# A change to a kernel

A Trainium2 kernel in Tile. Each change is traced through the code before it is run; then its result is given, and at the end why.

## The inputs

From the reference program:

~~~python
kernel_name = 'mk_adj_resnorm_d2_adj_512_0dd8aa'
def setup_inputs(seed: int = 0):
    np.random.seed(seed)
    _w = jnp.asarray
    def _rec_inputs():
        import jax
        import jax.numpy as jnp
        _gk = jax.random.key(seed)
        x = -0.0005207 + 1.001 * jax.random.normal(jax.random.fold_in(_gk, 1), (4096, 512), jnp.float32)
        _a = jax.random.bernoulli(jax.random.fold_in(_gk, 2), 0.00390625, (4096, 4096))
        _a = jnp.logical_or(_a, jnp.swapaxes(_a, -1, -2))
        _a = jnp.logical_or(_a, jnp.eye(4096, dtype=bool))
        _af = _a.astype(jnp.float32)
        adj = _af
        return x, adj
    x, adj = _rec_inputs()
    def _L0_gnn_setup():
        import jax, jax.numpy as jnp
        import numpy as np
        N, F, FH, H = (4096, 512, 64, 8)
        ALPHA = 0.2
        key = jax.random.key(seed)
        ks = jax.random.split(key, 6)
        X = jax.random.normal(ks[0], (N, F), dtype=jnp.float32)
        A = (jax.random.uniform(ks[1], (N, N)) < 0.02).astype(jnp.float32)
        glorot_w = (2.0 / (F + FH)) ** 0.5
        glorot_a = (2.0 / (FH + 1)) ** 0.5
        W = jax.random.normal(ks[2], (H, F, FH), dtype=jnp.float32) * glorot_w
        a_self = jax.random.normal(ks[3], (H, FH), dtype=jnp.float32) * glorot_a
        a_neigh = jax.random.normal(ks[4], (H, FH), dtype=jnp.float32) * glorot_a
        b = jnp.zeros((H, FH), dtype=jnp.float32)
        return {'X': X, 'A': A, 'W': W, 'a_self': a_self, 'a_neigh': a_neigh, 'b': b}
    _L0_gnn_all = _L0_gnn_setup()
    _L0_gnn_in = {k: v for k, v in _L0_gnn_all.items() if k in ('W', 'a_self', 'a_neigh', 'b', )}
    del _L0_gnn_all
    def _L1_gnn_setup():
        import jax, jax.numpy as jnp
        import numpy as np
        N = 4096
        DIM_IN = 512
        DIM_Q = 512
        DIM_K = 512
        N_GRAPHS = 32
        key = jax.random.key(seed)
        ks = jax.random.split(key, 9)
        x = jax.random.normal(ks[0], (N, DIM_IN), dtype=jnp.float32)
        b = jax.random.normal(ks[1], (N, N), dtype=jnp.float32)
        edge_encoding = jax.random.normal(ks[2], (N, N), dtype=jnp.float32)
        ptr = jnp.arange(N_GRAPHS + 1, dtype=jnp.int64) * (N // N_GRAPHS)
        s_in = 1.0 / np.sqrt(DIM_IN)
        Wq = jax.random.normal(ks[3], (DIM_Q, DIM_IN), dtype=jnp.float32) * s_in
        bq = jnp.zeros((DIM_Q,), dtype=jnp.float32)
        Wk = jax.random.normal(ks[4], (DIM_K, DIM_IN), dtype=jnp.float32) * s_in
        bk = jnp.zeros((DIM_K,), dtype=jnp.float32)
        Wv = jax.random.normal(ks[5], (DIM_K, DIM_IN), dtype=jnp.float32) * s_in
        bv = jnp.zeros((DIM_K,), dtype=jnp.float32)
        return {'x': x, 'b': b, 'edge_encoding': edge_encoding, 'ptr': ptr, 'Wq': Wq, 'bq': bq, 'Wk': Wk, 'bk': bk, 'Wv': Wv, 'bv': bv}
    _L1_gnn_all = _L1_gnn_setup()
    _L1_gnn_in = {k: v for k, v in _L1_gnn_all.items() if k in ('ptr', 'Wq', 'bq', 'Wk', 'bk', 'Wv', 'bv', )}
    del _L1_gnn_all
    return {
        "x": x,
        "adj": adj,
        "L0_gnn_W": _L0_gnn_in["W"],
        "L0_gnn_a_self": _L0_gnn_in["a_self"],
        "L0_gnn_a_neigh": _L0_gnn_in["a_neigh"],
        "L0_gnn_b": _L0_gnn_in["b"],
        "L1_gnn_ptr": _L1_gnn_in["ptr"],
        "L1_gnn_Wq": _L1_gnn_in["Wq"],
        "L1_gnn_bq": _L1_gnn_in["bq"],
        "L1_gnn_Wk": _L1_gnn_in["Wk"],
        "L1_gnn_bk": _L1_gnn_in["bk"],
        "L1_gnn_Wv": _L1_gnn_in["Wv"],
        "L1_gnn_bv": _L1_gnn_in["bv"],
    }
~~~

## The kernel

This version passes the check below. Parts that the changes do not touch are left out, as marked.

~~~python
import math
from contextlib import ExitStack
import concourse.bass as bass
import concourse.tile as tile
from concourse import mybir
from concourse.bass import ts
from concourse.masks import make_identity
from concourse._compat import with_exitstack
F32 = mybir.dt.float32
BF16 = mybir.dt.bfloat16
I32 = mybir.dt.int32
AF = mybir.ActivationFunctionType
OP = mybir.AluOpType
AX = mybir.AxisListType
PSUM = bass.MemoryType.PSUM
DRAM = bass.MemoryType.DRAM
P = 128
ALPHA = 0.2
EPS = 1e-5
OFF_MASK = -1000000.0
LOWEST = -3.4e38
def row_bcast(v, n):
    return bass.AP(tensor=v.tensor, offset=v.offset, ap=[[0, P], [1, n]])
# ... lines 24 to 41 left out
):
    nc = tc.nc
    N, F = x.shape
    H, _, FH = W.shape
    NT = N // P
    FC = F // P
    NPTR = ptr.shape[0]
    G = 4
    GF = G * FH
    NG = H // G
    HALF = N // 2
    scale = 1.0 / float(F) ** 0.5
    const = ctx.enter_context(tc.tile_pool(name="const", bufs=1))
    small = ctx.enter_context(tc.tile_pool(name="small", bufs=4))
    dram = ctx.enter_context(tc.tile_pool(name="dram", bufs=1, space=DRAM))
    h_d = dram.tile([N, GF * (NG - 1)], F32, name="h_d")
    x1_d = dram.tile([N, F], F32, name="x1_d")
    qT_d = dram.tile([F, N], F32, name="qT_d")
    ident = const.tile([P, P], F32, name="ident")
    make_identity(nc, ident)
    neg_half = const.tile([P, 1], F32, name="neg_half")
    nc.gpsimd.memset(neg_half, -0.5)
    def layernorm(dst, src):
        stats = small.tile([P, 6], F32, name="stats")
        nc.vector.bn_stats(stats, src)
        mv = small.tile([P, 2], F32, name="mv")
        nc.vector.bn_aggr(mv, stats)
        ve = small.tile([P, 1], F32, name="ve")
        nc.gpsimd.tensor_scalar_add(ve, mv[:, 1:2], EPS)
        rstd = small.tile([P, 1], F32, name="rstd")
        nc.gpsimd.tensor_tensor(rstd, ve, neg_half, OP.pow)
        nc.vector.tensor_scalar(dst, src, mv[:, 0:1], rstd, op0=OP.subtract, op1=OP.mult)
    def evacuate(i, dst, src):
        if i % 4 == 3:
            nc.vector.tensor_copy(dst, src)
        else:
            nc.scalar.copy(dst, src)
    gcol = const.tile([P, NT], F32, name="gcol")
    with tc.tile_pool(name="ids", bufs=1) as ids:
        p_i = ids.tile([P, NPTR], I32, name="p_i")
        nc.sync.dma_start(p_i, row_bcast(ptr, NPTR))
        p_f = ids.tile([P, NPTR], F32, name="p_f")
        nc.vector.tensor_copy(p_f, p_i)
        n_i = ids.tile([P, NT], I32, name="n_i")
        nc.gpsimd.iota(n_i, pattern=[[P, NT]], base=0, channel_multiplier=1)
        n_f = ids.tile([P, NT], F32, name="n_f")
# ... lines 88 to 93 left out
    with tc.tile_pool(name="head", bufs=1) as head, tc.tile_pool(
        name="xin", bufs=2
    ) as xin, tc.tile_pool(name="arow", bufs=3) as arow, tc.tile_pool(
        name="work", bufs=3
    ) as work, tc.tile_pool(name="pt", bufs=3) as ptp, tc.tile_pool(
        name="ps_t", bufs=3, space=PSUM
    ) as ps_t, tc.tile_pool(name="ps_o", bufs=2, space=PSUM) as ps_o:
        for g in range(NG):
            h0 = g * G
            w_sb = head.tile([P, FC, G, FH], F32, name="w_sb")
# ... lines 104 to 108 left out
            for name, v in (("as_b", a_self), ("an_b", a_neigh), ("b_b", b)):
                vecs[name] = head.tile([P, G, FH], F32, name=name)
# ... lines 111 to 114 left out
            feats = head.tile([P, NT, G, FH], F32, name="feats")
            s_col = head.tile([P, NT, G], F32, name="s_col")
            s_col2 = head.tile([P, NT, G], F32, name="s_col2")
            t_row = head.tile([P, G, N], F32, name="t_row")
            for j in range(NT):
                xt = xin.tile([P, F], F32, name="xt")
                nc.sync.dma_start(xt, x[ts(j, P), :])
                pt = ps_t.tile([P, FC, P], F32, name="ps_tr")
                for c in range(FC):
                    nc.tensor.transpose(pt[:, c, :], xt[:, ts(c, P)], ident)
                xT = xin.tile([P, FC, P], F32, name="xT")
                nc.scalar.copy(xT, pt)
                pf = ps_o.tile([P, GF], F32, name="ps_acc")
# ... lines 128 to 136 left out
                prod = xin.tile([P, G, FH], F32, name="prod")
                nc.vector.tensor_mul(prod, feats[:, j], vecs["as_b"])
                nc.vector.tensor_reduce(s_col[:, j, :], prod, AX.X, OP.add)
                prod = xin.tile([P, G, FH], F32, name="prod")
                nc.vector.tensor_mul(prod, feats[:, j], vecs["an_b"])
                t_col = small.tile([P, G], F32, name="t_col")
                nc.vector.tensor_reduce(t_col, prod, AX.X, OP.add)
                pb = ps_t.tile([P, G, P], F32, name="ps_tr")
# ... lines 145 to 150 left out
            for i in range(NT):
                a_half = []
                for q in range(2):
                    a_q = arow.tile([P, HALF], F32, name="a_q")
# ... lines 155 to 157 left out
                if g == NG - 1:
                    xt = xin.tile([P, F], F32, name="xt")
                    nc.sync.dma_start(xt, x[ts(i, P), :])
                    hp = xin.tile([P, GF * (NG - 1)], F32, name="hp")
                    nc.sync.dma_start(hp, h_d[ts(i, P), :])
                sums = small.tile([P, G], F32, name="sums")
                acc = ps_o.tile([P, G, FH], F32, name="ps_acc")
                for h in range(G):
                    d = work.tile([P, N], F32, name="d")
                    mx = small.tile([P, 2], F32, name="mx")
# ... lines 168 to 179 left out
                    nm = small.tile([P, 1], F32, name="nm")
# ... lines 181 to 184 left out
                    for k in range(NT // 8):
                        pt = ps_t.tile([P, 8, P], F32, name="ps_tr")
                        for u in range(8):
                            nc.tensor.transpose(pt[:, u, :], d[:, ts(8 * k + u, P)], ident)
                        pT = ptp.tile([P, 8, P], F32, name="pT")
# ... lines 190 to 199 left out
                rs = small.tile([P, G], F32, name="rs")
                nc.vector.reciprocal(rs, sums)
                o = xin.tile([P, G, FH], F32, name="o")
# ... lines 203 to 217 left out
    keep = ctx.enter_context(tc.tile_pool(name="keep", bufs=1))
    kT = keep.tile([P, FC, N], F32, name="kT")
    v_sb = keep.tile([P, NT, F], F32, name="v_sb")
    grow = keep.tile([P, N], BF16, name="grow")
    with tc.tile_pool(name="wts", bufs=1) as wts, tc.tile_pool(
        name="prep", bufs=3
    ) as prep, tc.tile_pool(name="x1T", bufs=2) as x1Tp, tc.tile_pool(
        name="ps_p", bufs=3, space=PSUM
    ) as ps_p, tc.tile_pool(name="ps_m", bufs=4, space=PSUM) as ps_m:
        wT = {}
        for name, w in (("k", Wk), ("v", Wv), ("q", Wq)):
            wT[name] = wts.tile([P, FC, F], F32, name="wT_" + name)
            for c in range(FC):
                wn = prep.tile([P, F], F32, name="xn")
                nc.sync.dma_start(wn, w[ts(c, P), :])
                pw = ps_p.tile([P, FC, P], F32, name="ps_tr")
# ... lines 234 to 236 left out
        bk_c = wts.tile([P, FC], F32, name="bk_c")
        bq_c = wts.tile([P, FC], F32, name="bq_c")
# ... lines 239 to 241 left out
        bv_b = wts.tile([P, F], F32, name="bv_b")
        nc.sync.dma_start(bv_b, row_bcast(bv, F))
        for k in range(NT // 4):
            pg = ps_p.tile([P, 4, P], F32, name="ps_tr")
# ... lines 246 to 251 left out
        for blk in range(NT // 4):
            x1T = x1Tp.tile([P, FC, 4, P], F32, name="x1T")
            for u in range(4):
                xn = prep.tile([P, F], F32, name="xn")
                nc.sync.dma_start(xn, x1_d[ts(4 * blk + u, P), :])
                px = ps_p.tile([P, FC, P], F32, name="ps_tr")
# ... lines 258 to 260 left out
            for c in range(FC):
                pk = ps_m.tile([P, 4 * P], F32, name="ps_mm")
# ... lines 263 to 273 left out
            for c in range(FC):
                pq = ps_m.tile([P, 4 * P], F32, name="ps_mm")
# ... lines 276 to 283 left out
                qs = prep.tile([P, 4 * P], F32, name="qs")
# ... lines 285 to 288 left out
            for u in range(4):
                pv = ps_m.tile([P, F], F32, name="ps_mm")
# ... lines 291 to 299 left out
    CH = 1024
    NB = 512
    with tc.tile_pool(name="rows", bufs=2) as rows, tc.tile_pool(
        name="score", bufs=2
    ) as score, tc.tile_pool(name="pt1", bufs=2) as ptp, tc.tile_pool(
        name="ps_s", bufs=2, space=PSUM
    ) as ps_s, tc.tile_pool(name="ps_t1", bufs=2, space=PSUM) as ps_t, tc.tile_pool(
        name="ps_o1", bufs=2, space=PSUM
    ) as ps_o:
        for i in range(NT):
            gi = gcol[:, i : i + 1]
            qT = rows.tile([P, FC, P], F32, name="qT")
            nc.sync.dma_start(qT, qT_d[:, ts(i, P)].rearrange("(c p) n -> p c n", p=P))
            x1t = rows.tile([P, F], F32, name="x1t")
            nc.sync.dma_start(x1t, x1_d[ts(i, P), :])
            s = score.tile([P, N], F32, name="s")
            mx = small.tile([P, N // NB], F32, name="mx1")
            a_c = None
            for n in range(N // NB):
                r = (n * NB) % CH
                if r == 0:
                    a_c = rows.tile([P, CH], F32, name="a_c")
                    nc.sync.dma_start(a_c, adj[ts(i, P), n * NB : n * NB + CH])
                pq = ps_s.tile([P, NB], F32, name="ps_qk")
# ... lines 324 to 334 left out
                w = rows.tile([P, NB], F32, name="w")
# ... lines 336 to 344 left out
            nm = small.tile([P, 1], F32, name="nm1")
            nc.vector.tensor_reduce(nm, mx, AX.X, OP.max, negate=True)
            den = small.tile([P, 1], F32, name="den")
            nc.scalar.activation(s, s, AF.Exp, bias=nm, scale=1.0, accum_out=den)
            nc.vector.scalar_tensor_tensor(s, grow, gi, s, op0=OP.is_equal, op1=OP.mult)
            po = ps_o.tile([P, F], F32, name="ps_pv")
            for k in range(NT // 8):
                pt = ps_t.tile([P, 8, P], F32, name="ps_tr")
                for u in range(8):
                    nc.tensor.transpose(pt[:, u, :], s[:, ts(8 * k + u, P)], ident)
                pT = ptp.tile([P, 8, P], F32, name="pT1")
# ... lines 356 to 361 left out
            rd = small.tile([P, 1], F32, name="rd")
            nc.vector.reciprocal(rd, den)
            y = rows.tile([P, F], F32, name="y")
# ... lines 365 to 368 left out
def broadcast_rows(v, parts, n):
    return bass.AP(tensor=v.tensor, offset=v.offset, ap=[[0, parts], [1, n]])
# ... lines 371 to 389 left out
):
    nc = tc.nc
    N, F = x.shape
    H, _, FH = W.shape
    NT = N // P
    FC = F // P
    PR = H // 2
    FP = 2 * FH
    BIG = 2.0**70
    MORE = 6
    FP8 = mybir.dt.float8e4
    C = 1024
    CT = C // P
    NCH = N // C
    HB = C // 2
    CK = 1024
    NPTR = ptr.shape[0]
    scale = 1.0 / float(F) ** 0.5
    S_MAX = 30.0
    P_MAX = math.exp((1.0 - ALPHA) * S_MAX)
    ctx.enter_context(tc.manual_schedule(engines={mybir.EngineType.PE}))
    const = ctx.enter_context(tc.tile_pool(name="fconst", bufs=1))
    first_pass = ExitStack()
    early = first_pass.enter_context(tc.tile_pool(name="early", bufs=1, side="right"))
    small = ctx.enter_context(tc.tile_pool(name="fsmall", bufs=3))
    dram = ctx.enter_context(tc.tile_pool(name="fdram", bufs=1, space=DRAM))
    g_d = dram.tile([PR, NT // 4, P, 4 * FP], F32, name="g_d")
    f_d = dram.tile([PR, NT // 4, P, 4 * 2 * FP], F32, name="f_d")
    pu_d = dram.tile([2 * H, N], F32, name="pu_d")
    at_d = dram.tile([NCH, NT, P, C], F32, name="at_d")
    hs_d = dram.tile([N, FP * (PR - 1)], F32, name="hs_d")
    ident = const.tile([P, P], F32, name="ident_f")
    make_identity(nc, ident)
    NE = 3 * H
    neg_half = const.tile([P, 1], F32, name="neg_half_f")
    nc.gpsimd.memset(neg_half, -0.5)
    neg_half_4 = const.tile([P, 4], F32, name="neg_half_4")
    nc.gpsimd.memset(neg_half_4, -0.5)
    neg_quarter = const.tile([P, 1], F32, name="neg_quarter")
    nc.gpsimd.memset(neg_quarter, -0.25)
    pick_col = const.tile([P, 1], F32, name="pick_col")
# ... lines 431 to 433 left out
    ones_col = const.tile([P, 1], F32, name="ones_col")
    nc.gpsimd.memset(ones_col, 1.0)
    ident_b = const.tile([P, P], BF16, name="ident_b")
    nc.vector.tensor_copy(ident_b, ident)
    d_all = const.tile([P, NT, H], F32, name="d_all")
    pu_all = const.tile([P, NT, 2, H], F32, name="pu_all")
    p_all, u_all = pu_all[:, :, 0, :], pu_all[:, :, 1, :]
    n0 = const.tile([P, NT], F32, name="n0")
    nb_all = const.tile([P, NT, H], F32, name="nb_all")
    e_all = early.tile([P, NT, 2, H], F32, name="e_all")
    e_b = const.tile([P, NT, H, 6], BF16, name="e_b")
    e_p = early.tile([P, NT, 32], BF16, name="e_p")
    nc.vector.memset(e_p, 0.0)
    nc.vector.memset(e_p[:, :, NE : NE + 1], 1.0)
    z_all = const.tile([P, NT, H], F32, name="z_all")
    binp = const.tile([P, N * N // (P * CK)], F32, name="binp")
    S_col = const.tile([P, PR], F32, name="S_col")
    def layernorm(tiles):
        n = len(tiles)
        stats = small.tile([P, n, 6], F32, name="stats_f")
        mv = small.tile([P, n, 2], F32, name="mv_f")
# ... lines 455 to 457 left out
        rstd = small.tile([P, n], F32, name="rstd_f")
        nc.gpsimd.tensor_scalar_add(rstd, mv[:, :, 1], EPS)
        nc.gpsimd.tensor_tensor(rstd, rstd, neg_half_4[:, :n], OP.pow)
        def finish(pinned=False):
            for u, src in enumerate(tiles):
                ins = nc.vector.tensor_scalar(
                    src, src, mv[:, u, 0:1], rstd[:, u : u + 1], op0=OP.subtract, op1=OP.mult
                )
                if pinned:
                    tc.keep_in_program_order(ins)
        return finish
    gfp = ctx.enter_context(tc.tile_pool(name="gs", bufs=2))
    fsp = ctx.enter_context(tc.tile_pool(name="fs", bufs=2))
    atp = ctx.enter_context(tc.tile_pool(name="at", bufs=6))
    qp = ctx.enter_context(tc.tile_pool(name="q", bufs=6))
    sgp = ctx.enter_context(tc.tile_pool(name="marks", bufs=18))
    rowp = ctx.enter_context(tc.tile_pool(name="rows_f", bufs=2))
    urowp = ctx.enter_context(tc.tile_pool(name="urows", bufs=1))
    evp = ctx.enter_context(tc.tile_pool(name="ev", bufs=1))
    hp_ = ctx.enter_context(tc.tile_pool(name="hout", bufs=1))
    ckp = ctx.enter_context(tc.tile_pool(name="ck", bufs=2))
    ps0 = ctx.enter_context(tc.tile_pool(name="ps_misc", bufs=1, space=PSUM))
    banks = [ps0]
    def misc(shape, dtype=F32):
        banks.append(banks.pop(0))
        return banks[-1].tile(shape, dtype, name="ps_m")
    turns = {"at": 0, "q": 0}
    more = {}
    def ring(name, pool, n):
        if name not in more:
            return pool
        k = turns[name] % (n + more[name][1])
        turns[name] += 1
        return pool if k < n else more[name][0]
    def partial_sums(dst, wide, rhs):
        for c in range(FC):
            nc.tensor.matmul(
                dst[32 * c : 32 * c + 32], wide[:, c, :32], rhs[:, c], start=True, stop=True
            )
    def sums_to_columns(dst, part):
        for m in range(FC):
            nc.tensor.matmul(
                dst[:, m : m + 1], part[:, ts(m, P)], pick_col, start=True, stop=True
            )
    ats = {}
    a_bs = {}
    pools = {}
    pools["adj"] = first_pass.enter_context(tc.tile_pool(name="adjp", bufs=3, side="right"))
    def load_adjacency(c, j):
        a_b = pools["adj"].tile([P, CT, 4 * P], FP8, name="a_b8")
        a_bs[c, j] = a_b
        return nc.gpsimd.dma_start(
            a_b, adj[ts(c, C), j * P : (j + 4) * P].rearrange("(t p) n -> p t n", p=P)
        )
    with tc.tile_pool(name="setup1", bufs=1, side="right") as one, tc.tile_pool(
        name="setup2", bufs=2, side="right"
    ) as two, tc.tile_pool(name="xtp", bufs=4, side="right") as xtp, tc.tile_pool(
        name="setup_rows", bufs=1, side="right"
    ) as late, tc.tile_pool(name="staged", bufs=3, side="right") as staged, tc.tile_pool(
        name="ps_setup", bufs=3, space=PSUM
    ) as pss, tc.tile_pool(name="ps_feat", bufs=2, space=PSUM) as psf:
        NB = NT // 4
        xts, xTs, pu_js, rows = {}, {}, {}, {}
        def tile_j(x, u):
            return x.rearrange("p (q n k) -> p q n k", q=2, k=2)[:, u // 2, :, u % 2]
        def load_rows(k):
            xts[k] = []
            for u in range(4):
                xt = xtp.tile([P, F], F32, name="xt_f")
                queue = nc.scalar if k else nc.sync
                queue.dma_start(xt, x[ts(4 * k + u, P), :])
                xts[k].append(xt)
        load_rows(0)
        FW = FH + 2
        w_sb = one.tile([P, FC, H, FW], F32, name="w_sb_f")
# ... lines 533 to 536 left out
        a_b2 = staged.tile([P, PR, 2, 2, FP], F32R, name="fst").bitcast(F32)
# ... lines 538 to 544 left out
        b_row = one.tile([P, H * FH], F32, name="b_row")
        nc.sync.dma_start(b_row, broadcast_rows(b, P, H * FH))
        b_col = one.tile([P, PR], F32, name="b_col")
# ... lines 548 to 552 left out
        for c in range(FC):
            prod = qp.tile([P, C], F32, name="q").rearrange("p (k h o) -> p k h o", k=2, h=H)
# ... lines 555 to 557 left out
        powers = one.tile([P, 5, H], F32, name="powers")
        for i, v in enumerate((ALPHA, 1.0, ALPHA - 1.0, 1.0 - ALPHA, -ALPHA)):
            nc.vector.memset(powers[:, i, :], v)
        xs = one.tile([P, FC, NB], F32, name="xs")
        def turn_rows(k):
            xT = xTs[k] = two.tile([P, FC, 4, P], F32, name="xT_f")
            pts = {}
            order = [(u, c) for u in range(4) for c in range(FC)]
            for u, c in order if k == 0 else sorted(order, key=lambda x: x[1]):
                if u == 0:
                    last = k == 0 and c == FC - 1
                    pts[c] = misc([P, 4, P]) if last else pss.tile([P, 4, P], F32, name="ps_set")
# ... lines 570 to 575 left out
        def exponentials(k, u, sc):
            j = 4 * k + u
            if u == 0:
                pu_js[k] = two.tile([P, 4, 2, H], F32, name="pu_j")
            st = small.tile([P, 5, H], F32, name="st")
# ... lines 581 to 590 left out
        def parts_of_exponentials(k):
            blk = slice(4 * k, 4 * k + 4)
            nc.vector.tensor_scalar_mul(
                nb_all[:, blk, :], d_all[:, blk, :], -BIG * (1.0 + 2.0**-23)
            )
            eb = e_b[:, blk]
            for i in range(2):
                src = e_all[:, blk, i, :]
                rest = small.tile([P, 4, H], F32, name="rest")
                nc.vector.tensor_copy(eb[:, :, :, 3 * i], src)
                nc.vector.tensor_sub(rest, src, eb[:, :, :, 3 * i])
                nc.vector.tensor_copy(eb[:, :, :, 3 * i + 1], rest)
                nc.vector.tensor_sub(eb[:, :, :, 3 * i + 2], rest, eb[:, :, :, 3 * i + 1])
            nc.vector.tensor_copy(
                e_p[:, blk, :NE].rearrange("p j (m h) -> p j h m", h=H), eb[:, :, :, :3]
            )
            nc.vector.tensor_scalar_mul(eb[:, :, :, :3], eb[:, :, :, :3], -1.0)
        def rows_of_exponentials(k):
            pr = pss.tile([2 * H, 4, P], F32, name="ps_set")
            for u in range(4):
                nc.tensor.transpose(
                    pr[:, u, :], pu_js[k][:, u].rearrange("p k h -> p (k h)"), ident
                )
            row = rows[k] = late.tile([2 * H, 4 * P], F32, name="pu_row")
            nc.scalar.copy(
                row.rearrange("p (q n k) -> p q k n", q=2, k=2),
                pr.rearrange("p (q k) n -> p q k n", q=2),
            )
            nc.gpsimd.dma_start(pu_d[:, ts(k, 4 * P)], row)
        def columns_of_exponentials(k):
            pc = pss.tile([P, 4, 2 * H], F32, name="ps_set")
            for u in range(4):
                nc.tensor.transpose(pc[:, u, :], rows[k][:, ts(u, P)], ident[: 2 * H, : 2 * H])
            nc.vector.tensor_copy(
                pu_all[:, 4 * k : 4 * k + 4].rearrange("p u k h -> p u (k h)"), pc
            )
        sums, pairs = {}, {}
        def features(k, u):
            pf = psf.tile([P, 2, HB], F32, name="ps_fe")
# ... lines 630 to 641 left out
            if u % 2 == 0:
                sums[k, u // 2] = qp.tile([P, C], F32, name="q").rearrange(
# ... lines 644 to 652 left out
        def first_scores():
            ps = pss.tile([P, 4, H, 2], F32, name="ps_set")
# ... lines 655 to 666 left out
        def scaled_features(k, u):
            j, v, i = 4 * k + u, u // 2, u % 2
            fb = sums[k, v][:, i]
            if i == 0:
                pairs[k, v] = (
                    qp.tile([P, C], F32, name="q").rearrange("p (r u n) -> p r u n", r=PR, u=2),
                    staged.tile([P, PR, 2, 2, FP], F32R, name="fst"),
# ... lines 674 to 693 left out
            if i:
# ... lines 695 to 697 left out
                ):
                    nc.gpsimd.dma_start(dst[:, k, :, ts(v, n)].rearrange("r p n -> p r n"), src)
        turn_rows(0)
        for k in range(NB):
            for u in range(4):
                features(k, u)
                if u == (0 if k else 2) and k + 1 < NB:
                    turn_rows(k + 1)
                    if k + 2 < NB:
                        load_rows(k + 2)
                if u == 1 and k:
                    rows_of_exponentials(k - 1)
                if u == 2 and k:
                    columns_of_exponentials(k - 1)
                if u == 2 and k == 0:
                    first_scores()
                    for v in range(3):
# ... lines 715 to 717 left out
                if k == NB - 1 and u == 0:
                    xsum = one.tile([P, FC], F32, name="xsum")
                    nc.vector.tensor_reduce(xsum, xs, AX.X, OP.add)
                    xsum_b = one.tile([P, FC, 32], F32, name="xsum_b")
                    nc.vector.tensor_copy(xsum_b, xsum[:, :, None].to_broadcast([P, FC, 32]))
                if k == NB - 1 and u == 1:
                    pS = pss.tile([P, H * FH], F32, name="ps_set")
# ... lines 725 to 727 left out
                    S_part = one.tile([P, H * FH], F32, name="S_part")
                    nc.scalar.copy(S_part, pS)
            parts_of_exponentials(k)
            if k in (1, 3, 5):
                tc.keep_in_program_order(load_adjacency(0, 2 * (k - 1)))
        rows_of_exponentials(NB - 1)
        pS = pss.tile([P, PR], F32, name="ps_set")
# ... lines 735 to 738 left out
        columns_of_exponentials(NB - 1)
    psa = ctx.enter_context(tc.tile_pool(name="ps_acc_f", bufs=1, space=PSUM))
    dens = psa.tile([P, HB], F32, name="dens")
    nc.vector.memset(dens, 0.0)
    okp = const.tile([P, 1], F32, name="okp")
    tot = const.tile([1, 2], F32, name="tot")
    def kind_of_scores(lp):
        ok = lp.tile([P, 5], F32, name="ok")
        ext = lp.tile([P, 5], F32, name="ext")
        for i, (v, op) in enumerate(
            ((p_all, OP.max), (d_all, OP.max), (p_all, OP.min), (d_all, OP.min))
        ):
            rows = lp.tile([P, NT], F32, name="rows")
# ... lines 752 to 759 left out
    def kind_of_graphs(lp):
        p_i = lp.tile([NPTR, 1], I32, name="p_if")
        nc.sync.dma_start(p_i, ptr[:, None])
        p_f = lp.tile([NPTR, 1], F32, name="p_ff")
        nc.vector.tensor_copy(p_f, p_i)
        n_i = lp.tile([NPTR, 2, NT], I32, name="n_if")
        nc.gpsimd.iota(n_i, pattern=[[P - 1, 2], [P, NT]], base=0, channel_multiplier=0)
        n_f = lp.tile([NPTR, 2, NT], F32, name="n_ff")
        nc.vector.tensor_copy(n_f, n_i)
        nc.vector.tensor_scalar(n_f, n_f, p_f, None, op0=OP.is_ge)
        yield 0.0
        pg = misc([1, 2 * NT])
        nc.tensor.matmul(
            pg, ones_col[:NPTR], n_f.rearrange("p a b -> p (a b)"), start=True, stop=True
        )
        gid = lp.tile([1, 2, NT], F32, name="gid")
        nc.vector.tensor_copy(gid.rearrange("p a b -> p (a b)"), pg)
        same = lp.tile([1, NT], F32, name="same")
        nc.vector.tensor_tensor(same, gid[:, 0, :], gid[:, 1, :], OP.is_equal)
        new = lp.tile([1, NT], F32, name="new")
# ... lines 780 to 784 left out
    def kind_of_inputs(lp):
        bad = lp.tile([P, 2], F32, name="bad")
        nc.vector.tensor_reduce(bad[:, 0:1], binp, AX.X, OP.add)
        nc.vector.tensor_scalar(bad[:, 1:2], bad[:, 0:1], 0.0, None, op0=OP.is_le)
        nc.vector.tensor_add(okp, okp, bad[:, 1:2])
        yield 0.0
        pk = dens[0:1, 0:1]
        nc.tensor.matmul(pk, okp, ones_col, start=True, stop=True)
        nc.vector.tensor_add(tot[:, 1:2], tot[:, 0:1], pk)
        nc.vector.tensor_scalar(tot[:, 0:1], tot[:, 1:2], 6.0 * P + NT - 0.5, None, op0=OP.is_lt)
        nc.vector.tensor_copy(flag, tot[:, 0:1])
        yield 0.3
    L1 = {}
    def weights_of_layer_1(keep, wp):
        L1["M"] = keep.tile([P, FC, F], F32, name="M_sb")
        L1["wvT"] = keep.tile([P, FC, F], F32, name="wvT")
        L1["zb"] = keep.tile([P, FC], F32, name="zb")
        L1["ub"] = keep.tile([P, F], F32, name="ub")
        L1["cb"] = keep.tile([P, 1], F32, name="cb")
        L1["bv"] = keep.tile([P, F], F32, name="bv_row")
        nc.sync.dma_start(L1["bv"], broadcast_rows(bv, P, F))
        cols = {}
        for name, v in (("q", bq), ("k", bk)):
            cols[name] = wp.tile([P, FC], F32, name="b_" + name)
# ... lines 809 to 813 left out
        for name, w in (("q", Wq), ("k", Wk), ("v", Wv)):
            yield 6.0
            ws[name] = wp.tile([P, FC, F], F32, name="w_" + name)
# ... lines 817 to 838 left out
        kb = wp.tile([P, FC, P], F32, name="kb")
# ... lines 840 to 863 left out
    def layer_1(blk, x1b, lp, lp1, lp2):
        x1T = lp2.tile([P, FC, 4 * P], F32, name="x1T")
# ... lines 866 to 872 left out
        a4 = lp.tile([P, 4, P], F32, name="a4")
# ... lines 874 to 881 left out
        off = small.tile([P, 4], F32, name="off")
        rr = small.tile([P, 4], F32, name="rr")
        yield
        zT = lp1.tile([P, FC, 4 * P], F32, name="zT")
        for c in range(FC):
# ... lines 887 to 896 left out
            if c == 1:
                for u in range(4):
# ... lines 899 to 901 left out
                    xu = lp.tile([P, F], F32, name="y_f")
# ... lines 903 to 911 left out
        ns = lp1.tile([P, 4, P], F32, name="ns")
        nm = small.tile([P, 4], F32, name="nm_f")
# ... lines 914 to 936 left out
        eb = small.tile([P, 4], F32, name="eb")
        nc.gpsimd.tensor_add(eb, nm, rr)
        den = small.tile([P, 4], F32, name="den_f")
# ... lines 940 to 948 left out
        e0 = small.tile([P, 4], F32, name="e0")
# ... lines 950 to 952 left out
        rd = small.tile([P, 4], F32, name="rd_f")
# ... lines 954 to 956 left out
        def values(u):
            pv = misc([P, F])
            for f in range(FC):
                nc.tensor.matmul(
                    pv,
                    x1T[:, f, ts(u, P)],
                    L1["wvT"][:, f, :],
                    start=(f == 0),
                    stop=(f == FC - 1),
                )
            vs[u] = lp.tile([P, F], F32, name="v_t")
            nc.vector.tensor_add(vs[u], pv, L1["bv"])
        def rows_out(us):
            ys = []
            for u in us:
                po = misc([P, F])
                nc.tensor.matmul(po, pT[:, u, :], vs[u], start=True, stop=True)
                y = lp.tile([P, F], F32, name="y_f")
                nc.vector.scalar_tensor_tensor(
                    y, po, rd[:, u : u + 1], x1b[:, u, :], op0=OP.mult, op1=OP.add
                )
                ys.append(y)
            layernorm(ys)()
            for i, u in enumerate(us):
                queue = nc.sync if blk >= NT // 4 - 2 else nc.gpsimd
                queue.dma_start(out[ts(4 * blk + u, P), :], ys[i])
        values(0)
        pp = misc([P, 4, P])
        for u in range(4):
            nc.tensor.transpose(pp[:, u, :], ns[:, u, :], ident)
        pT = lp1.tile([P, 4, P], F32, name="pT_f")
        nc.scalar.copy(pT, pp)
        values(1)
        yield
# ... lines 991 to 995 left out
        if blk == NT // 4 - 1:
            rows_out((2,))
            rows_out((3,))
        else:
            rows_out((2, 3))
        yield
    checked = []
    def bring(r, c, j):
        if r:
            at = ats[r, c, j] = ring("at", atp, 6).tile([P, C], F32R, name="at")
            nc.sync.dma_start(at.bitcast(F32), at_d[c, j])
            return
        if j % 2:
            return
        if j % 4 == 0 and (c, j) not in a_bs:
            load_adjacency(c, j)
        pairs = a_bs[c, j - j % 4].rearrange("p t n -> p (t n)").bitcast(BF16)
        pairs = pairs.rearrange("p (t k n) -> p t k n", t=CT, k=2)[:, :, j % 4 // 2, :]
        pt = misc([P, CT, P], BF16)
        for t in range(CT):
            nc.tensor.transpose(pt[:, t, :], pairs[:, t, :], ident_b)
        both = pt.rearrange("p t n -> p (t n)").bitcast(FP8).rearrange("p (n k) -> p n k", k=2)
        for k in range(2):
            at = ats[r, c, j + k] = ring("at", atp, 6).tile([P, C], F32R, name="at")
            nc.scalar.copy(at, both[:, :, k])
            nc.gpsimd.dma_start(at_d[c, j + k], at.bitcast(F32))
    def load_block():
        k = len(checked)
        per = N // CK
        if k < per * NT:
            ck = ckp.tile([P, CK], F32, name="ck")
            ins = nc.sync.dma_start(ck, adj[ts(k // per, P), ts(k % per, CK)])
            if k < 2:
                tc.keep_in_program_order(ins)
            checked.append(ck)
    def check_block(k):
        ck = checked[k]
        tc.keep_in_program_order(nc.scalar.activation(ck, ck, AF.Square, bias=neg_half))
        nc.scalar.activation(
            ck, ck, AF.Abs, bias=neg_quarter, accum_out=binp[:, k : k + 1]
        )
    def rows_of_layer_0(blk, hst, lp):
        x1b = lp.tile([P, 4, F], F32, name="x1b")
        for u in range(4):
            it = 4 * blk + u
            nc.sync.dma_start(x1b[:, u, :], x[ts(it, P), :])
            hp = lp.tile([P, F - FP], F32, name="hp_l")
            nc.sync.dma_start(hp, hs_d[ts(it, P), :])
            for dst, src in (
                (x1b[:, u, : F - FP], hp),
                (x1b[:, u, F - FP :], hst[:, it % CT, :]),
            ):
                nc.vector.scalar_tensor_tensor(dst, src, 0.0, dst, op0=OP.max, op1=OP.add)
        plan["F"] = layernorm([x1b[:, u, :] for u in range(4)])
        return x1b
    def sums_to_rows(r, c, acc, accf, ae, u_row, later_by):
        its = slice(c * CT, (c + 1) * CT)
        pair = slice(2 * r, 2 * r + 2)
        y = evp.tile([P, C], F32, name="ys")
# ... lines 1055 to 1063 left out
        dcs = evp.tile([P, HB], F32, name="dcs")
        nc.scalar.copy(dcs, dens)
        if r == 0:
            aes = hp_.tile([P, CT, FP], F32, name="hst")
            aes = aes.rearrange("p t n -> p (t n)")[:, :HB]
            nc.scalar.copy(aes, ae)
        def pieces():
            if r < PR - 1:
                yield later_by
            if r == 0:
# ... lines 1074 to 1077 left out
                spare = hp_.tile([P, CT, FP], F32, name="hst")
# ... lines 1079 to 1110 left out
            parts = small.tile([P, 2, 4, 2, 2], F32, name="parts")
# ... lines 1112 to 1121 left out
            rd = small.tile([P, CT, 2], F32, name="rd2")
# ... lines 1123 to 1128 left out
            hst = hp_.tile([P, CT, FP], F32, name="hst")
# ... lines 1130 to 1149 left out
                def second():
                    rows = rows_of_layer_0(2 * c + 1, hst, pools["lp"])
                    plan["b"] = layer_1(2 * c + 1, rows, *args)
                    yield
# ... lines 1154 to 1158 left out
    PLAN = [("E", "b"), ("b", "Fb"), ("b", "a"), ("Ra", "a"), ("Fa", "b"), ("ba", "b")]
    PLANS = PLAN + [("ab", ""), ("aaba", "")], PLAN + [("a", ""), ("aa", "a")]
    plan = {"b": None}
    def run_plan(todo, pinned=False):
        for k in todo:
            if k == "F":
                plan[k](pinned)
                continue
            gen = ends[0] if k == "E" else plan[k]
            if gen is not None:
                next(gen)
            if k == "E":
                ends.pop(0)
    state = {"credit": 0.0}
    def run_pieces(budget):
        state["credit"] += budget
        while state["credit"] > 0.0 and (work or ends):
            queue = ends or work
            try:
                state["credit"] -= next(queue[0])
            except StopIteration:
                queue.pop(0)
        if not (work or ends):
            state["credit"] = 0.0
    steps = [(r, c, j) for r in range(PR) for c in range(NCH) for j in range(NT)]
    def main_pass(r, ae=None, wide=4):
        for c in range(NCH):
            p_row = []
            for h in range(2):
                p_row.append(rowp.tile([P, C], F32, name=f"p_row{h}"))
                nc.sync.dma_start(p_row[h], broadcast_rows(pu_d[2 * r + h, ts(c, C)], P, C))
            u_row = urowp.tile([P, C], F32, name="u_row")
# ... lines 1191 to 1195 left out
            def pieces(c, group, place):
                if r == PR - 1 and c:
                    run_plan(PLANS[c == NCH - 1][group][place])
                elif place == (r == 0):
                    run_pieces(0.75 * wide)
            def sums_over_a(c, cycle):
                for j in cycle:
                    a_j = ats[r, c, j].bitcast(BF16).rearrange("p (n k) -> p n k", k=2)
                    for s in range(2):
                        lo = 32 * (2 * (j % 2) + s)
                        nc.tensor.matmul(
                            ae[lo : lo + NE + 1, :],
                            e_p[:, j, : NE + 1],
                            a_j[:, ts(s, HB), 1],
                            start=(j < 2),
                            stop=(j >= NT - 2),
                        )
            acc = psa.tile([P, 2, HB], F32, name="acc")
            accf = psa.tile([P, 2, HB], F32, name="accf")
            marks = {}
            for j0 in range(0, NT, wide):
                at_step = steps.index((r, c, j0))
                cycle = range(j0, j0 + wide)
                f_s, g_s = {}, {}
                for k in range(j0 // 4, (j0 + wide) // 4):
                    f_s[k] = fsp.tile([P, 4, 2, FP], F32R, name="f_s")
# ... lines 1222 to 1224 left out
                    g_s[k] = gfp.tile([P, 4, 2, FH], F32, name="g_s")
                    nc.sync.dma_start(g_s[k].rearrange("p u h o -> p (u h o)"), g_d[r, k])
                if at_step == 0:
                    for j in cycle:
                        bring(0, 0, j)
                follow = [
                    x
                    for x in steps[at_step + wide : at_step + 2 * wide]
                    if x[0] == r or x[0] < PR - 1 or x[2] < 4
                ]
                qs = {}
                for j in cycle:
                    for h in range(2):
                        hh = 2 * r + h
                        q = qs[j, h] = ring("q", qp, 6).tile([P, C], F32, name="q")
                        d_j = d_all[:, j, hh : hh + 1]
                        nc.vector.scalar_tensor_tensor(
                            q, p_row[h], d_j, ats[r, c, j].bitcast(F32), op0=OP.max, op1=OP.mult
                        )
                        mark = marks[j, h] = sgp.tile([P, C], FP8, name="mark")
                        if j % 4 == 3 and h == 1:
                            nc.vector.tensor_scalar(
                                mark, q, d_j, None, op0=OP.is_gt, saturate=False
                            )
                        else:
                            nc.scalar.activation(
                                mark,
# ... lines 1252 to 1256 left out
                            )
                for j in cycle:
                    for w in range(2):
                        for s in range(2):
                            nc.tensor.matmul(
                                accf[:, s, :],
                                f_s[j // 4][:, j % 4, w, :],
                                ats[r, c, j][:, ts(s, HB)],
                                start=(j == 0 and w == 0),
                                stop=(j == NT - 1 and w == 1),
                            )
# ... lines 1268 to 1313 left out
    keep = ctx.enter_context(tc.tile_pool(name="keep_f", bufs=1))
    wide_passes = ExitStack()
    at2 = wide_passes.enter_context(tc.tile_pool(name="more_at", bufs=MORE))
    q2 = wide_passes.enter_context(tc.tile_pool(name="more_q", bufs=2))
    more["at"], more["q"] = (at2, MORE), (q2, 2)
    with tc.tile_pool(name="ps_ae", bufs=1, space=PSUM) as psx:
        ae = psx.tile([P, HB], F32, name="ae")
# ... lines 1321 to 1325 left out
    banks.extend([ctx.enter_context(tc.tile_pool(name="ps_misc2", bufs=2, space=PSUM))] * 2)
    with tc.tile_pool(name="wl1", bufs=1, side="right") as wp:
# ... lines 1328 to 1338 left out
    with tc.tile_pool(name="lp", bufs=2) as lp, tc.tile_pool(
        name="lp1", bufs=1
    ) as lp1, tc.tile_pool(name="lp2", bufs=2) as lp2:
# ... lines 1342 to 1346 left out
def tile_gat_then_graph_attention(ctx: ExitStack, tc: tile.TileContext, *args: bass.AP):
    nc = tc.nc
    keep = ctx.enter_context(tc.tile_pool(name="flag", bufs=1))
    flag = keep.tile([1, 1], I32, name="flag")
    adjacency_streamed_path(tc, flag, *args)
    other = nc.values_load(flag[0:1, 0:1], min_val=0, max_val=1)
    with tc.If(other > 0):
        general_path(tc, *args)
_INS = [
# ... lines 1356 to 1369 left out
_OUTS = [((4096, 512), "float32")]
def kernel(**inputs):
# ... lines 1372 to 1378 left out
    for name in _INS:
        a = _np.ascontiguousarray(inputs[name])
        arrays[f"in_{name}_dram"] = a
        args.append(nc.dram_tensor(f"in_{name}_dram", a.shape, _mybir.dt.from_np(a.dtype), kind="ExternalInput").ap())
    for i, (shape, dtype) in enumerate(_OUTS):
        dt = _mybir.dt.from_np(_np.dtype(dtype))
        args.append(nc.dram_tensor(f"out_{i}_dram", shape, dt, kind="ExternalOutput").ap())
# ... lines 1386 to 1391 left out
~~~

## The check

Each version is built for the chip and then run in the instruction-level simulator with its race detector on. The run must end, and the outputs must be finite and agree with the reference within bounds. A version can fail by a data race, a semaphore race, a deadlock, NaN or inf, wrong values, a read of memory that it has not written, or a refusal by the build. The simulator fills memory that was never written with NaN and refuses most reads of bytes that still belong to an earlier tile. Tile gives a tile its slot at its first write; tiles of one tag take their slots in the order in which the code first writes them, while other ready work may be reordered; a deadlock over slots is found when the kernel is built.

## Change 1, to the kernel above

~~~diff
--- before.py
+++ after.py
@@ -484,11 +484,11 @@
     turns = {"at": 0, "q": 0}
     more = {}
     def ring(name, pool, n):
+        k = turns[name]
+        turns[name] += 1
         if name not in more:
             return pool
-        k = turns[name] % (n + more[name][1])
-        turns[name] += 1
-        return pool if k < n else more[name][0]
+        return pool if k % (n + more[name][1]) < n else more[name][0]
     def partial_sums(dst, wide, rhs):
         for c in range(FC):
             nc.tensor.matmul(
@@ -509,6 +509,25 @@
         return nc.gpsimd.dma_start(
             a_b, adj[ts(c, C), j * P : (j + 4) * P].rearrange("(t p) n -> p t n", p=P)
         )
+    def bring(r, c, j):
+        if r:
+            at = ats[r, c, j] = ring("at", atp, 6).tile([P, C], F32R, name="at")
+            nc.sync.dma_start(at.bitcast(F32), at_d[c, j])
+            return
+        if j % 2:
+            return
+        if j % 4 == 0 and (c, j) not in a_bs:
+            load_adjacency(c, j)
+        pairs = a_bs[c, j - j % 4].rearrange("p t n -> p (t n)").bitcast(BF16)
+        pairs = pairs.rearrange("p (t k n) -> p t k n", t=CT, k=2)[:, :, j % 4 // 2, :]
+        pt = misc([P, CT, P], BF16)
+        for t in range(CT):
+            nc.tensor.transpose(pt[:, t, :], pairs[:, t, :], ident_b)
+        both = pt.rearrange("p t n -> p (t n)").bitcast(FP8).rearrange("p (n k) -> p n k", k=2)
+        for k in range(2):
+            at = ats[r, c, j + k] = ring("at", atp, 6).tile([P, C], F32R, name="at")
+            nc.scalar.copy(at, both[:, :, k])
+            nc.gpsimd.dma_start(at_d[c, j + k], at.bitcast(F32))
     with tc.tile_pool(name="setup1", bufs=1, side="right") as one, tc.tile_pool(
         name="setup2", bufs=2, side="right"
     ) as two, tc.tile_pool(name="xtp", bufs=4, side="right") as xtp, tc.tile_pool(
@@ -720,6 +739,8 @@
                     nc.vector.tensor_reduce(xsum, xs, AX.X, OP.add)
                     xsum_b = one.tile([P, FC, 32], F32, name="xsum_b")
                     nc.vector.tensor_copy(xsum_b, xsum[:, :, None].to_broadcast([P, FC, 32]))
+                if k == NB - 1:
+                    bring(0, 0, 2 * u)
                 if k == NB - 1 and u == 1:
                     pS = pss.tile([P, H * FH], F32, name="ps_set")
                     partial_sums(
@@ -730,12 +751,12 @@
             parts_of_exponentials(k)
             if k in (1, 3, 5):
                 tc.keep_in_program_order(load_adjacency(0, 2 * (k - 1)))
-        rows_of_exponentials(NB - 1)
         pS = pss.tile([P, PR], F32, name="ps_set")
         sums_to_columns(pS, S_part)
         nc.vector.scalar_tensor_tensor(
             S_col, b_col, float(N), pS, op0=OP.mult, op1=OP.add
         )
+        rows_of_exponentials(NB - 1)
         columns_of_exponentials(NB - 1)
     psa = ctx.enter_context(tc.tile_pool(name="ps_acc_f", bufs=1, space=PSUM))
     dens = psa.tile([P, HB], F32, name="dens")
@@ -1000,25 +1021,6 @@
             rows_out((2, 3))
         yield
     checked = []
-    def bring(r, c, j):
-        if r:
-            at = ats[r, c, j] = ring("at", atp, 6).tile([P, C], F32R, name="at")
-            nc.sync.dma_start(at.bitcast(F32), at_d[c, j])
-            return
-        if j % 2:
-            return
-        if j % 4 == 0 and (c, j) not in a_bs:
-            load_adjacency(c, j)
-        pairs = a_bs[c, j - j % 4].rearrange("p t n -> p (t n)").bitcast(BF16)
-        pairs = pairs.rearrange("p (t k n) -> p t k n", t=CT, k=2)[:, :, j % 4 // 2, :]
-        pt = misc([P, CT, P], BF16)
-        for t in range(CT):
-            nc.tensor.transpose(pt[:, t, :], pairs[:, t, :], ident_b)
-        both = pt.rearrange("p t n -> p (t n)").bitcast(FP8).rearrange("p (n k) -> p n k", k=2)
-        for k in range(2):
-            at = ats[r, c, j + k] = ring("at", atp, 6).tile([P, C], F32R, name="at")
-            nc.scalar.copy(at, both[:, :, k])
-            nc.gpsimd.dma_start(at_d[c, j + k], at.bitcast(F32))
     def load_block():
         k = len(checked)
         per = N // CK
@@ -1224,9 +1226,6 @@
                     )
                     g_s[k] = gfp.tile([P, 4, 2, FH], F32, name="g_s")
                     nc.sync.dma_start(g_s[k].rearrange("p u h o -> p (u h o)"), g_d[r, k])
-                if at_step == 0:
-                    for j in cycle:
-                        bring(0, 0, j)
                 follow = [
                     x
                     for x in steps[at_step + wide : at_step + 2 * wide]
~~~

### Trace

1. The hunks, in order.
 - `ring` now advances `turns[name]` even while `more` is empty. This touches tags "at" and "q".
 - `bring` is defined before the setup block. It touches `ats`, `a_bs`, the `misc` PSUM bank, `atp` and `at_d`.
 - In setup block k = NB-1, each u calls `bring(0, 0, 2 * u)`.
 - `rows_of_exponentials(NB - 1)` moves below the `pS` tile, on tag "ps_set".
 - The old `bring` definition goes.
 - The `at_step == 0` loop over `bring(0, 0, j)` goes.

2. Are the names that `bring` uses bound at the earlier call? `ats`, `a_bs`, `pools["adj"]`, `load_adjacency`, `misc`, `ident_b`, `at_d`, `atp`, `CT` and `FP8` all are, before the setup block. None belongs to the setup pools, so every name resolves.

3. Are the adjacency bytes there? NT = 32, so NB = 8. Blocks k = 1, 3, 5 run `load_adjacency(0, 2 * (k - 1))`, giving j = 0, 4, 8 in the three "adjp" slots. In block 7 the calls are j = 0, 2, 4, 6, reading `a_bs[0,0]` twice and `a_bs[0,4]` twice. Both are loaded and tracked, so this source is sound.

4. PSUM of the early brings: `pt = misc([P, CT, P], BF16)` is 8*128*2 = 2048 bytes, one bank, from `banks = [ps0]` with one buffer. Brings 0, 2, 4 and 6 take turns. Each `pt` is freed once its two `nc.scalar.copy(at, both[:, :, k])` have run. Brings 0, 2 and 4 need six `at` tiles, so bring 6's transposes get the bank.

5. The `at` slots. `more` is filled only later, by `more["at"], more["q"] = (at2, MORE), (q2, 2)`. During setup `if name not in more: return pool` therefore holds for all eight tiles:
 - turns 0 to 5: at0 to at5 fill the six `atp` slots;
 - turns 6 and 7: at6 and at7 also come from `atp`, not from `at2`.
The new counter only affects later calls: turn 8 has 8 % 12 = 8 and goes to `at2`, turn 12 goes to `atp`. It does not redirect turns 6 and 7. Hence at6 needs a slot released by an earlier `at`, the first in line being at0.

6. What releases at0? Its readers are the copy to `at_d`, two `scalar_tensor_tensor` per j in the main pass, the `accf` matmuls, and in pass 0 `a_j = ats[r, c, j].bitcast(BF16)` inside `sums_over_a`, accumulating into `ae`. The release needs every accessor.

7. Which `wide` does pass 0 use? The call is in left-out lines 1321 to 1325. The printed lines around it name `wide_passes`, give six extra `at` and two extra `q` buffers and 18 marks, and `f_s` and `g_s` have two buffers each. The diff replaces the `at_step == 0` loop by brings of exactly j = 0..7. With wide = 4 the `follow` slice would be j = 4..7, already brought. With wide = 8 it is j = 8..15, continuing exactly. The printed lines point to 8, though the call itself is unseen.

8. First cycle with wide = 8, on PE. `tc.manual_schedule(engines={mybir.EngineType.PE})` keeps PE in code order. The `accf` loop runs j = 0..7 and reads `ats[r, c, j][:, ts(s, HB)]`; at j = 6 it needs at6 written. Could `sums_over_a` on j = 0 stand earlier? Between its definition and the end of the `accf` loop, the only gaps (1222 to 1224, 1252 to 1256) lie inside the `f_s` load and the mark activation. Its call therefore follows in 1268 to 1313, after `accf` of j = 6.

9. The cycle closes: the ACT copy into at6 waits for the release of at0. That release waits for the `sums_over_a` matmuls on at0. They stand behind the `accf` matmuls of at6 on PE, which wait for the copy into at6. Reordering on ACT or DVE does not help, since the blocked order is PE's. In the version before, `more` was filled by then, and at6 and at7 took turns 6 and 7 in `at2`.

10. Would "q" repeat the problem? Setup tiles come from `qp.tile` directly without `ring`, and in pass 0 the main pass calls `ring` only with `more` filled. Pass 0's turns are therefore unchanged for "q".

11. The `pS` move: `S_part` is written by `nc.scalar.copy(S_part, pS)` in block 7, before `sums_to_columns`. `rows[NB - 1]` is still written before `columns_of_exponentials(NB - 1)` reads it. "ps_set" has three buffers, each consumed by a following evacuation. No fault appears there.

12. Weighing: the names, adjacency bytes, misc bank and `pS` order hold. Eight live `at` tiles in a six-slot pool, all needed before the last PE reader of the first, form a cycle on any schedule if wide is 8. The build would meet it while allocating slots, before any value exists. The remaining doubt is the unseen `wide`. The forecast is a deadlock over the `at` slots.

Verdict before the run: it deadlocks (chance of passing: 6 in 100).

### Result

The version deadlocked.

~~~text
DeadlockException: Deadlock detected!
Tile g_s_1795 (needed by I-1796, InstDMACopy from kernel.py::1228) is waiting for a slot of tag 'g_s' (without tag= or offset=, a tile's tag is its name) of pool 'gs' (bufs=2); all of that tag's slots are held by g_s_1517, g_s_1521.
Tile u_row_2644 (needed by I-2645, InstDMACopy from kernel.py::1194) is waiting for a slot of tag 'u_row' (without tag= or offset=, a tile's tag is its name) of pool 'urows' (bufs=1); all of that tag's slots are held by u_row_1510.
Tile p_row0_3818 (needed by I-3819, InstDMACopy from kernel.py::1191) is waiting for a slot of tag 'p_row0' (without tag= or offset=, a tile's tag is its name) of pool 'rows_f' (bufs=2); all of that tag's slots are held by p_row0_1506, p_row0_2640.
Tile p_row1_3820 (needed by I-3821, InstDMACopy from kernel.py::1191) is waiting for a slot of tag 'p_row1' (without tag= or offset=, a tile's tag is its name) of pool 'rows_f' (bufs=2); all of that tag's slots are held by p_row1_1508, p_row1_2642.
Tile at_1439 (needed by I-1440, InstTensorCopy from kernel.py::529) is waiting for a slot of tag 'at' (without tag= or offset=, a tile's tag is its name) of pool 'at' (bufs=6); all of that tag's slots are held by at_1309, at_1312, at_1353, at_1356, at_1403, at_1406.
Tile f_s_1797 (needed by I-1798, InstDMACopy from kernel.py::1224) is waiting for a slot of tag 'f_s' (without tag= or offset=, a tile's tag is its name) of pool 'fs' (bufs=2); all of that tag's slots are held by f_s_1519, f_s_1793.
Tile q_1555 (needed by I-1556, InstTensorScalarPtr from kernel.py::1240) is waiting for a slot of tag 'q' (without tag= or offset=, a tile's tag is its name) of pool 'q' (bufs=6); all of that tag's slots are held by q_1523, q_1527, q_1531, q_1535, q_1539, q_1543.
[cut]
~~~

## Trying a fix

Steps 5 to 9 found this fault. at_1439, written at line 529, is at6. The six tiles from at_1309 to at_1406 fill the six slots of pool 'at'. A repair can leave bring 6 until `more` is filled, so that turns 6 and 7 reach `at2`. The message is cut.

~~~diff
--- before.py
+++ after.py
@@ -740,5 +740,5 @@
                     xsum_b = one.tile([P, FC, 32], F32, name="xsum_b")
                     nc.vector.tensor_copy(xsum_b, xsum[:, :, None].to_broadcast([P, FC, 32]))
-                if k == NB - 1:
+                if k == NB - 1 and u < 3:
                     bring(0, 0, 2 * u)
                 if k == NB - 1 and u == 1:
@@ -1227,4 +1227,6 @@
                     g_s[k] = gfp.tile([P, 4, 2, FH], F32, name="g_s")
                     nc.sync.dma_start(g_s[k].rearrange("p u h o -> p (u h o)"), g_d[r, k])
+                if at_step == 0:
+                    bring(0, 0, 6)
                 follow = [
                     x
~~~

Setup brings j = 0 to 5 into the six slots of `atp`, with the counter left at 6. Bring 6 then runs at step 0 with `more` filled and takes turns 6 and 7 from `at2`, as the passing kernel did, before the `accf` matmuls on PE. No space is added. The remaining risks are that `wide` is likely but not visibly 8, and that the early transposes in the shared misc bank or the moved `pS` hide a second fault. Chance of passing: 86 in 100.

The patched version passed the check.

The run confirms that six early `at` tiles fit and that bring 6 is sound at `at_step == 0`; the patched version was not run on a chip. The patch cures the fault. It gives up the early transposes and copies of j = 6 and 7, and keeps those of j = 0 to 5. The deadlock message already pointed to `wide` = 8, since both `g_s` tiles of the first cycle hold slots; what still rests on left-out lines is the place of the `sums_over_a` call. Leaving bring 6 until `more` is filled is one repair and not the only one: eight buffers in `atp` would break this cycle too, if the space allowed them. The moved `pS` passed with the rest, untested alone.

## Why change 1 failed

Deciding rule, from the code and the message: tiles needed together before the first release must not outnumber the slots that they can take. The kernel before the change was protected by creating all eight tiles at `at_step == 0`, after `more["at"]` was set, so that the last two lay in `at2`. An advancing counter in `ring` cannot give a slot in a pool that has not yet joined.

On a chip. The build stops while the instructions are being ordered, so no program exists and nothing reaches a chip.

The trace in hindsight. The forecast of the trace was right. Steps 5, 8 and 9 decided it, and they hold: eight tiles in six slots, with PE order closing the cycle.

Step 7 inferred `wide` = 8 from printed lines and the diff, with the call itself in left-out lines. The message settles it: `g_s_1517` and `g_s_1521` both belong to the first cycle, which takes one `g_s` per four j. Step 8 placed the call of `sums_over_a` in left-out lines. The `f_s` slots agree that PE had passed `accf` of j = 3 and stood before the end of the second group, but the message does not name the reader that holds the `at` tiles. `q_1555` does not contradict step 10: with ids four apart it is turn 8, and 8 modulo 8 is 0, back in `qp`; it waits downstream.

The patched version passed with the changed counter, the early brings of 0, 2 and 4 and the moved `pS` in place, which agrees with steps 3, 4 and 11.

To carry over. When tile creation is moved ahead of the point where a second pool joins a ring, count the tiles made before that point against the first pool's slots, and check whether an in-order engine needs the extra tile before it finishes reading the oldest one.
